# Sharing the RoPE low-part subtraction for keys between the vector and GpSimd engines

A Trainium2 kernel in raw Bass, reviewed for correctness before it was run.

## The reference

~~~python
import numpy as np
import jax
import jax.numpy as jnp
def _softmax(x, axis=-1):
    return jax.nn.softmax(x, axis=axis)
def _gelu(x):
    return jax.nn.gelu(x, approximate=True)
def _silu(x):
    return jax.nn.silu(x)
def _sigmoid(x):
    return jax.nn.sigmoid(x)
def _layernorm(x, axis=-1, eps=1e-05):
    m = jnp.mean(x, axis=axis, keepdims=True)
    v = jnp.var(x, axis=axis, keepdims=True)
    return (x - m) / jnp.sqrt(v + eps)
def _scatter_add(tgt, idx, src, axis=0):
    return tgt.at[idx].add(src)
def _segment_sum(src, seg, n):
    return jax.ops.segment_sum(src, seg, n)
kernel_name = 'mk_seq_preln_d1_jaxref_r8_47c918'
def setup_inputs(seed: int=0):
    np.random.seed(seed)
    _w = jnp.asarray
    def _L0_attn_setup():
        import jax, jax.numpy as jnp
        import numpy as np
        import math
        N_HEADS = 16
        def rotate_half(x):
            x1 = x[..., :x.shape[-1] // 2]
            x2 = x[..., x.shape[-1] // 2:]
            return jnp.concatenate([-x2, x1], axis=-1)
        key = jax.random.key(seed)
        ks = jax.random.split(key, 3)
        B, S, D = (2, 256, 256)
        x = jax.random.normal(ks[0], (B, S, D), dtype=jnp.float32)
        w_qkv = jax.random.normal(ks[1], (D, 3 * D), dtype=jnp.float32) * (1.0 / math.sqrt(D))
        b_qkv = jnp.zeros((3 * D,), dtype=jnp.float32)
        w_o = jax.random.normal(ks[2], (D, D), dtype=jnp.float32) * (1.0 / math.sqrt(D))
        b_o = jnp.zeros((D,), dtype=jnp.float32)
        return {'x': x, 'w_qkv': w_qkv, 'b_qkv': b_qkv, 'w_o': w_o, 'b_o': b_o}
    _L0_attn_in = _L0_attn_setup()
    def _L0_ffn_setup():
        import jax, jax.numpy as jnp
        import numpy as np
        B, S, D_IN, D_OUT = (4, 256, 256, 256)
        EPS = 1e-10
        key = jax.random.key(seed)
        kx, kw, kb = jax.random.split(key, 3)
        x = jax.random.normal(kx, (B, S, D_IN), dtype=jnp.float32)
        weight = jax.random.normal(kw, (D_OUT, D_IN), dtype=jnp.float32) * 0.02
        bias = jax.random.normal(kb, (D_OUT,), dtype=jnp.float32) * 0.02
        return {'x': x, 'weight': weight, 'bias': bias}
    _L0_ffn_in = _L0_ffn_setup()
    _d = {'L0_attn_x': _L0_attn_in['x'], 'L0_attn_w_qkv': _L0_attn_in['w_qkv'], 'L0_attn_b_qkv': _L0_attn_in['b_qkv'], 'L0_attn_w_o': _L0_attn_in['w_o'], 'L0_attn_b_o': _L0_attn_in['b_o'], 'L0_ffn_weight': _L0_ffn_in['weight'], 'L0_ffn_bias': _L0_ffn_in['bias']}
    _x0 = _d['L0_attn_x']
    _d['L0_attn_x'] = jax.random.normal(jax.random.fold_in(jax.random.key(seed), 1), (8, 256, 256), dtype=_x0.dtype)
    del _x0
    return _d
def reference(L0_attn_x, L0_attn_w_qkv, L0_attn_b_qkv, L0_attn_w_o, L0_attn_b_o, L0_ffn_weight, L0_ffn_bias):
    def _L0_attn_ref(x, w_qkv, b_qkv, w_o, b_o):
        import jax, jax.numpy as jnp
        import numpy as np
        import math
        N_HEADS = 16
        def rotate_half(x):
            x1 = x[..., :x.shape[-1] // 2]
            x2 = x[..., x.shape[-1] // 2:]
            return jnp.concatenate([-x2, x1], axis=-1)
        B, S, D = x.shape
        H = N_HEADS
        hd = D // H
        qkv = x @ w_qkv + b_qkv
        qkv = qkv.reshape(B, S, H, 3 * hd).transpose(0, 2, 1, 3)
        q, k, v = jnp.split(qkv, 3, axis=-1)
        inv_freq = 1.0 / 10000.0 ** (jnp.arange(0, hd, 2, dtype=jnp.float32) / hd)
        t = jnp.arange(S, dtype=jnp.float32)
        freq = jnp.einsum('s,f->sf', t, inv_freq)
        emb = jnp.concatenate([freq, freq], axis=-1)[None, None]
        sin_cach = jnp.sin(emb)
        cos_cach = jnp.cos(emb)
        cos, sin = (sin_cach, cos_cach)
        q = q * cos + rotate_half(q) * sin
        k = k * cos + rotate_half(k) * sin
        logits = jnp.einsum('bhqd,bhkd->bhqk', q, k) / math.sqrt(hd)
        causal = jnp.tril(jnp.ones((S, S), dtype=bool))[None, None]
        logits = jnp.where(causal, logits, jnp.float32(-9000000000000000.0))
        score = jax.nn.softmax(logits, axis=-1)
        attn = jnp.einsum('bhqk,bhkd->bhqd', score, v)
        attn = attn.transpose(0, 2, 1, 3).reshape(B, S, D)
        return attn @ w_o + b_o
    def _L0_ffn_ref(x, weight, bias):
        import jax, jax.numpy as jnp
        import numpy as np
        B, S, D_IN, D_OUT = (4, 256, 256, 256)
        EPS = 1e-10
        scale = jnp.mean(jnp.abs(weight))
        w_t = jnp.clip(jnp.round(weight / (scale + EPS)), -1.0, 1.0)
        w_ste = weight + jax.lax.stop_gradient(w_t * scale - weight)
        return jnp.einsum('bsi,oi->bso', x, w_ste) + bias
    x = L0_attn_x
    x = x + _L0_attn_ref(_layernorm(x, axis=-1), L0_attn_w_qkv, L0_attn_b_qkv, L0_attn_w_o, L0_attn_b_o)
    x = x + _L0_ffn_ref(_layernorm(x, axis=-1), L0_ffn_weight, L0_ffn_bias)
    return x
_drawn_inputs = setup_inputs
def setup_inputs(seed=0):
    import zlib
    import numpy as np
    out = dict(_drawn_inputs(seed))
    spreads = {'L0_attn_b_qkv': (0.0, 0.1), 'L0_attn_b_o': (0.0, 0.1)}
    factors = {'L0_ffn_bias': 2.938}
    for name, (base, spread) in spreads.items():
        noise = np.random.default_rng([zlib.crc32(name.encode()), seed]).standard_normal(out[name].shape)
        drawn = base * np.exp(spread * noise) if base else spread * noise
        out[name] = jnp.asarray(drawn.astype(out[name].dtype))
    for name, factor in factors.items():
        out[name] = (out[name] * factor).astype(out[name].dtype)
    return out
~~~

## The kernel before

This version passed the check below.

Parts that the change does not touch are left out, as marked.

~~~python
from contextlib import ExitStack
import numpy as np
import concourse.bass as bass
from concourse import mybir
F32 = mybir.dt.float32
F32R = mybir.dt.float32r
BF16 = mybir.dt.bfloat16
ALU = mybir.AluOpType
ACT = mybir.ActivationFunctionType
AX = mybir.AxisListType
P = 128
B, S, D = 8, 256, 256
H, HD = 16, 16
T = S // P
C = D // P
HALF = HD // 2
ROWS = 32
STRIPS = P // ROWS
STEP = ROWS // HALF
MASK_ROWS = ROWS - 2
MOVES = 12
Q = H // 4
G = H // 4
VW = 32
THIRDS = 3
SESSIONS = 2 * THIRDS
SLOTS = 3
EPS = 1e-5
TERNARY_EPS = 1e-10
MASKED = -9e15
WEIGHT_SCALE = (HD ** -0.5, 1.0, 1.0)
C_ID = 0
C_COS, C_SIN = C_ID + P, C_ID + P + S
C_Q = C_SIN + S
C_K = C_Q + S
C_MASK = C_K + S
C_SHIFT = C_MASK + ROWS
C_END = C_SHIFT + 2 * P - ROWS
# ... lines 39 to 54 left out
def layer_kernel(nc, x, w_qkv, b_qk, b_v, w_o, b_o, w_f, b_f, consts, out):
    ctx = ExitStack()
    with ctx:
        def sb(name, shape, dt=F32):
            return ctx.enter_context(nc.sbuf_tensor(name, shape, dt))
        def sem(name):
            return ctx.enter_context(nc.semaphore(name))
# ... lines 62 to 120 left out
        def bank(name):
            return ctx.enter_context(nc.psum_tensor(name, [P, 512], F32))
        def two_banks(name):
            return ctx.enter_context(nc.psum_tensor(name, [P, 2, 512], F32))
# ... lines 125 to 168 left out
        TURNS = B + 3
# ... lines 170 to 187 left out
        GROUP_SESSIONS = (2, 3, 5, 6)
        ot_banks = [c_ps, pv_ps]
        block = ctx.enter_context(nc.Block())
        @block.sync
        def _(sp):
            sp.dma_start(xs[:, 0], x[0].rearrange("(t p) d -> p t d", p=P)).then_inc(x_in[0], 16)
            sp.dma_start(ident, consts[:, C_ID:C_COS]).then_inc(ident_in, 16)
            sp.dma_start(const[:, C_COS:C_Q], consts[:, C_COS:C_Q]).then_inc(tables_in, 16)
            sp.dma_start(bias_in_qk[:], b_qk).then_inc(bias_in, 16)
            sp.dma_start(xs[:, 1], x[1].rearrange("(t p) d -> p t d", p=P)).then_inc(x_in[1], 16)
            sp.dma_start(const[:, C_Q:C_MASK], consts[:, C_Q:C_MASK]).then_inc(rows_const_in, 16)
            sp.dma_start(const[:, C_MASK:C_END], consts[:, C_MASK:C_END]).then_inc(masks_in, 16)
            sp.dma_start(wf[:], w_f.rearrange("(c p) n -> p c n", p=P)).then_inc(wf_in, 16)
            sp.dma_start(wo[:], w_o.rearrange("(c p) n -> p c n", p=P)).then_inc(wo_in, 16)
            sp.dma_start(bias_v[:], b_v).then_inc(bias_in, 16)
            for i, b in enumerate((b_o, b_f)):
                sp.dma_start(linear_bias[:, i, :],
                             b.rearrange("(a n) -> a n", a=1).to_broadcast([P, D])).then_inc(linear_bias_in, 16)
            for n in range(2, B):
                sp.dma_start(xs[:, n], x[n].rearrange("(t p) d -> p t d", p=P)).then_inc(x_in[n], 16)
            def move_high(z, j):
                if z < SLOTS:
                    wait(sp, rows_filled, z + 1)
                wait(sp, scoret_done, SESSIONS * (z - SLOTS + 1))
                wait(sp, roped_h[j], z + 1)
                for e in range(2):
                    for product, place in (((0, e), (1, e)), ((0, e), (0, 2 + e)))[j]:
                        sp.dma_start(rows[z % SLOTS][place:P:STEP, product, j].bitcast(F32),
                                     rope_h[:, j, e, :].bitcast(F32)).then_inc(qk_in[z % SLOTS], 16)
            def move_low(z, j):
                wait(sp, roped_l[j], z + 1)
                for e in range(2):
                    product, place = ((0, 2 + e), (1, e))[j]
                    sp.dma_start(rows[z % SLOTS][place:P:STEP, product, j].bitcast(F32),
                                 rope_l[:, j, e, :].bitcast(F32)).then_inc(qk_in[z % SLOTS], 16)
            def move_maxima(b):
                for i, (made, src) in enumerate(((maxh_made, max_h), (maxl_made, max_l))):
                    wait(sp, made, b + 1)
                    sp.dma_start(rows[b % SLOTS][MASK_ROWS + i:P:ROWS, 1, 0].bitcast(F32),
                                 src[:].bitcast(F32)).then_inc(max_rows[b % SLOTS], 16)
            def store(c, part):
                wait(sp, y_made, c + part + 1)
                ts = tiles(c, part)
                sp.dma_start(out[c].rearrange("(t p) d -> p t d", p=P)[:, ts.start:ts.stop],
                             xs[:, c, ts.start:ts.stop]).then_inc(y_out, 16)
            for turn in range(TURNS):
                z, a, b, c = turn, turn - 1, turn - 2, turn - 3
                do(b, move_maxima)
                do(z, move_high, 0)
                do(z, move_high, 1)
                do(z, move_low, 0)
                do(z, move_low, 1)
                do(c, store, 0)
                once(c == B - 1, store, c, 1)
            sp.wait_ge(y_out, 16 * (B + 1))
        @block.gpsimd
        def _(pool):
            nc.gpsimd.memset(zeros_bf[:], 0.0).then_inc(zeros_made, 1)
            nc.gpsimd.memset(minus_half[:], -0.5).then_inc(half_made, 1)
            def inverse_deviation(dst, mv, step_sem, made_sem, n, ts):
                ts = slice(ts.start, ts.stop)
                nc.gpsimd.tensor_scalar(dst[:, 0, ts], mv[:, ts, 1], 1.0, EPS, ALU.mult, ALU.add).then_inc(step_sem, 1)
                nc.gpsimd.tensor_scalar(dst[:, 3, ts], mv[:, ts, 0], -1.0, None, ALU.mult).then_inc(step_sem, 1)
                wait(pool, step_sem, 3 * n + 1)
                nc.gpsimd.tensor_tensor(dst[:, 1, ts], dst[:, 0, ts], minus_half[:, ts], ALU.pow).then_inc(step_sem, 1)
                wait(pool, step_sem, 3 * n + 3)
                nc.gpsimd.tensor_tensor(dst[:, 2, ts], dst[:, 3, ts], dst[:, 1, ts], ALU.mult).then_inc(made_sem, 1)
            def deviation(z):
                wait(pool, var_made, z + 1)
                wait(pool, xn_made, z)
                if z == 0:
                    wait(pool, half_made, 1)
                inverse_deviation(rstd, mean_var, rstd_step, rstd_made, z, range(T))
            def deviation2(c, part):
                wait(pool, var2_made, c + part + 1)
                wait(pool, xn2_made, c)
                inverse_deviation(rstd2, mean_var2, rstd2_step, rstd2_made, c + part, tiles(c, part))
            def fill_constants():
                nc.gpsimd.memset(ones[:], 1.0).then_inc(ones_made, 1)
                for i in range(SLOTS):
                    nc.gpsimd.memset(v[i][:, :, :, HD:VW], 1.0).then_inc(v_ones_made, 1)
            def rope_sum(z, j):
                wait(pool, rope_mul, 2 * z + j + 1)
                wait(pool, roped_l[j], z)
                nc.gpsimd.tensor_tensor(roped[:, j, 0], rope_c[:, j, 0], rope_s[:, j, 0], ALU.subtract)
                nc.gpsimd.tensor_tensor(roped[:, j, 1], rope_c[:, j, 1], rope_s[:, j, 1], ALU.add).then_inc(rope_made[j], 1)
            def rope_low(z, j):
                wait(pool, roped_h[j], z + 1)
                wait(pool, qk_in[(z - 1) % SLOTS], 16 * MOVES * ((z - 1) // SLOTS + 1) if z > 0 else 0)
                nc.gpsimd.tensor_tensor(rope_l[:, j], roped[:, j], rope_h[:, j].bitcast(F32), ALU.subtract).then_inc(roped_l[j], 1)
            def causal(b, m):
                wait(pool, exp_done, SESSIONS * b + m + 1)
                _, _, heads = scoret_third(m)
                blk = probs[m // THIRDS][:, m % THIRDS].rearrange("p g (h q) -> p (g h) q", h=len(heads))[:, :, 0:P]
                nc.gpsimd.affine_select(out=blk, in_=blk, compare_op=ALU.is_ge, fill=0.0, base=0,
                                        pattern=[[0, blk.shape[1]], [1, P]],
                                        channel_multiplier=-1).then_inc(causal_done, 1)
            def add_bias(c):
                if c == 0:
                    wait(pool, attn_bias_made, 1)
                wait(pool, x2_made, c)
                nc.gpsimd.tensor_tensor(x_bias[:], xs[:, c], spread(attn_bias[:], 1, T), ALU.add).then_inc(x_bias_made, 1)
            def add_bias2(c, part):
                if c == 0:
                    wait(pool, linear_bias_in, 32)
                wait(pool, x2_made, c + part + 1)
                wait(pool, y_made, c)
                ts = tiles(c, part)
                nc.gpsimd.tensor_tensor(x2_bias[:, ts.start:ts.stop], x2[:, ts.start:ts.stop],
                                        spread(linear_bias[:, 1], 1, len(ts)), ALU.add).then_inc(x2_bias_made, 1)
            for turn in range(TURNS):
                z, a, b, c = turn, turn - 1, turn - 2, turn - 3
                do(z, deviation)
                once(turn == 0, fill_constants)
                do(c, deviation2, 0)
                once(c == B - 1, deviation2, c, 1)
                do(b, causal, 0)
                do(c, add_bias2, 0)
                once(c == B - 1, add_bias2, c, 1)
                do(b, causal, 1)
                do(z, rope_sum, 0)
                do(z, rope_low, 0)
                do(b, causal, 2)
                do(z, rope_sum, 1)
                do(b, causal, 3)
                do(b, add_bias)
                do(b, causal, 4)
                do(b, causal, 5)
        @block.scalar
        def _(act):
            for c in range(C):
                act.dma_start(wqkv[:, c, :], w_qkv[c * P:(c + 1) * P, :]).then_inc(wqkv_in, 16)
            def high_weights(i):
                if i == 0:
                    act.wait_ge(wqkv_in, 32)
                cols = slice(i * D, (i + 1) * D)
                nc.scalar.activation(w_h[:, :, cols], wqkv[:, :, cols], ACT.Copy, scale=WEIGHT_SCALE[i]).then_inc(wh_made, 1)
            def fill_rows(i):
                act.wait_ge(rows_const_in, 16)
                for j, at in enumerate((C_Q, C_K)):
                    last = nc.scalar.copy(rows[i][:, 1, j], spread(const[:, at:at + S], 1, Q))
                last.then_inc(rows_filled, 1)
            def normalise(dst, src, rs, made, ts):
                for t in ts:
                    last = nc.scalar.activation(dst[:, t], src[:, t], ACT.Identity, bias=rs[:, 2, t:t + 1],
                                                scale=rs[:, 1, t:t + 1])
                last.then_inc(made, 1)
            def first_normalise(z):
                wait(act, rstd_made, z + 1)
                wait(act, xnt_ps, z)
                normalise(xn, xs[:, z], rstd, xn_made, range(T))
            def xn_high(z):
                wait(act, xnt_ps, z + 1)
                wait(act, v_ps, z)
                nc.scalar.copy(xn_h[:].rearrange("p c s -> p (c s)"), a0_ps[:]).then_inc(xnh_made, 1)
            def v_copy(z):
                wait(act, v_ps, z + 1)
                wait(act, pv_done, G * (z - SLOTS + 1))
                nc.scalar.copy(v[z % SLOTS][:, :, :, 0:HD],
                               a1_ps[:].rearrange("p (t h d) -> p t h d", t=T, h=H)).then_inc(v_made, 1)
            def rope_high(z, j):
                wait(act, rope_made[j], z + 1)
                wait(act, qk_in[(z - 1) % SLOTS], 16 * MOVES * ((z - 1) // SLOTS + 1) if z > 0 else 0)
                nc.scalar.copy(rope_h[:, j], roped[:, j]).then_inc(roped_h[j], 1)
            def max_high(b):
                wait(act, maxt_ps, b + 1)
                if b > 0:
                    wait(act, max_rows[(b - 1) % SLOTS], 32 * ((b - 1) // SLOTS + 1))
                nc.scalar.copy(max_h[:], scoret_ps[0:H, 0, 0:S]).then_inc(maxh_made, 1)
            def exps(b, m):
                if m % THIRDS == 0:
                    wait(act, pv_done, G * (b - 1) + 2 * (m // THIRDS) + 2)
                wait(act, scoret_done, SESSIONS * b + m + 1)
                nc.scalar.activation(probs[m // THIRDS][:, m % THIRDS], scoret_banks(b, m)[:], ACT.Exp).then_inc(exp_done, 1)
            def o_copy(c, octet):
                wait(act, pv_done, G * c + 2 * octet + 2)
                nc.scalar.copy(o_t[c % 2][:, octet, :], pv_ps[:]).then_inc(o_made[octet], 1)
            def high_output_weights():
                act.wait_ge(wo_in, 16)
                nc.scalar.copy(wo_h[:], wo[:]).then_inc(woh_made, 1)
            def attn_high(c, part):
                wait(act, attnt_ps, c + part + 1)
                nc.scalar.copy(attn_h[:, :, tokens(c, part)], channels_first(c, part)).then_inc(attnh_made, 1)
            def second_normalise(c, part):
                wait(act, rstd2_made, c + part + 1)
                normalise(xn2, x2, rstd2, xn2_made, tiles(c, part))
            def xn2_high(c, part):
                wait(act, xn2t_ps, c + part + 1)
                nc.scalar.copy(xn2_h[:, :, tokens(c, part)], channels_first(c, part)).then_inc(xn2h_made, 1)
            for turn in range(TURNS):
                z, a, b, c = turn, turn - 1, turn - 2, turn - 3
                once(turn == 0, high_weights, 0)
                do(z, first_normalise)
                do(c, o_copy, 1)
                do(b, max_high)
                once(turn == 0, high_weights, 1)
                do(z, xn_high)
                once(turn == 0, high_weights, 2)
                once(turn < SLOTS, fill_rows, turn)
                once(turn == 1, high_output_weights)
                do(b, exps, 0)
                do(c, attn_high, 0)
                once(c == B - 1, attn_high, c, 1)
                do(b, exps, 1)
                do(z, v_copy)
                do(b, exps, 2)
                do(z, rope_high, 0)
                do(c, second_normalise, 0)
                once(c == B - 1, second_normalise, c, 1)
                do(b, exps, 3)
                do(z, rope_high, 1)
                do(c, xn2_high, 0)
                once(c == B - 1, xn2_high, c, 1)
                do(b, exps, 4)
                do(b, o_copy, 0)
                do(b, exps, 5)
        @block.vector
        def _(dve):
            def low_weights(i):
                dve.wait_ge(wh_made, i + 1)
                cols = slice(i * D, (i + 1) * D)
                nc.vector.scalar_tensor_tensor(w_l[:, :, cols], wqkv[:, :, cols], WEIGHT_SCALE[i],
                                               w_h[:, :, cols].bitcast(F32), ALU.mult, ALU.subtract).then_inc(wl_made, 1)
            def masks():
                dve.wait_ge(masks_in, 16)
                nc.vector.tensor_copy(shift_bf[:], const[:, C_SHIFT:C_END]).then_inc(masks_made, 1)
                nc.vector.tensor_copy(mask_bf[:], spread(const[:, C_MASK:C_SHIFT], 1, Q)).then_inc(masks_made, 1)
            def scale_bias():
                dve.wait_ge(bias_in, 32)
                for j in range(2):
                    nc.vector.tensor_scalar(bias_qk[:, 2 * j:2 * j + 2], bias_in_qk[:, 2 * j:2 * j + 2], WEIGHT_SCALE[j],
                                            None, ALU.mult).then_inc(qk_scaled, 1)
            def bias_columns():
                dve.wait_ge(bias_in, 32)
                nc.vector.tensor_copy(bias_v_cols[:], spread(bias_v[:], 2, P)).then_inc(bias_cols_made, 1)
            def add_attn_bias():
                dve.wait_ge(attn_bias_ps, 1)
                dve.wait_ge(linear_bias_in, 32)
                nc.vector.tensor_tensor(attn_bias[:], c_ps[:, 0:D], linear_bias[:, 0], ALU.add).then_inc(attn_bias_made, 1)
            def ternary_sum():
                dve.wait_ge(wf_in, 16)
                nc.vector.tensor_reduce(wf_abs[:, 0:1], wf[:], AX.XY, ALU.add,
                                        apply_absolute_value=True).then_inc(wf_step, 1)
# ... lines 431 to 433 left out
                dve.wait_ge(wf_step, 2)
                nc.vector.tensor_scalar(wf_scale[:, 1:2], wf_scale[:, 0:1], TERNARY_EPS, 0.5, ALU.add, ALU.mult)
                nc.vector.tensor_scalar(wf_scale[:, 2:3], wf_scale[:, 0:1], TERNARY_EPS, -0.5, ALU.add,
                                        ALU.mult).then_inc(wf_step, 1)
                dve.wait_ge(wf_step, 3)
                nc.vector.tensor_scalar(wf_up[:], wf[:], wf_scale[:, 1:2], None, ALU.is_gt)
                nc.vector.tensor_scalar(wf_down[:], wf[:], wf_scale[:, 2:3], None, ALU.is_lt).then_inc(wf_step, 1)
                dve.wait_ge(wf_step, 4)
                nc.vector.tensor_tensor(wf_t[:], wf_up[:], wf_down[:], ALU.subtract).then_inc(wf_ready, 1)
            def statistics(n, st, mv, src, step, made, ts):
                for t in ts:
                    nc.vector.bn_stats(st[:, t], src[:, t]).then_inc(step, 1)
                for t in ts:
                    wait(dve, step, T * n + t + 1)
                    last = nc.vector.bn_aggr(mv[:, t], st[:, t])
                last.then_inc(made, 1)
            def low_output_weights():
                dve.wait_ge(woh_made, 1)
                nc.vector.tensor_tensor(wo_l[:], wo[:], wo_h[:].bitcast(F32), ALU.subtract).then_inc(wol_made, 1)
            def first_statistics(z):
                wait(dve, x_in[z], 16)
                wait(dve, rstd_made, z)
                statistics(z, stats, mean_var, xs[:, z], stats_step, var_made, range(T))
            def xn_low(z):
                wait(dve, xnh_made, z + 1)
                nc.vector.tensor_tensor(xn_l[:].rearrange("p c s -> p (c s)"), a0_ps[:],
                                        xn_h[:].bitcast(F32).rearrange("p c s -> p (c s)"),
                                        ALU.subtract).then_inc(xnl_made, 1)
            def rope_products(z, j):
                wait(dve, qk_ps, 2 * z + j + 1)
                wait(dve, rope_made[j], z)
                if z == 0:
                    wait(dve, qk_scaled, 2)
                    wait(dve, tables_in, 16)
                src = (a1_ps, a0_ps)[j]
                half = [src[:, e * S:(e + 1) * S] for e in range(2)]
                offset = [bias_qk[:, 2 * j + e:2 * j + e + 1] for e in range(2)]
                for e in range(2):
                    nc.vector.scalar_tensor_tensor(rope_c[:, j, e], half[e], offset[e], cos_tab, ALU.add, ALU.mult)
                for e in range(2):
                    last = nc.vector.scalar_tensor_tensor(rope_s[:, j, e], half[1 - e], offset[1 - e], sin_tab,
                                                          ALU.add, ALU.mult)
                last.then_inc(rope_mul, 1)
            def rope_low(z, j):
                wait(dve, roped_h[j], z + 1)
                wait(dve, qk_in[(z - 1) % SLOTS], 16 * MOVES * ((z - 1) // SLOTS + 1) if z > 0 else 0)
                nc.vector.tensor_tensor(rope_l[:, j], roped[:, j], rope_h[:, j].bitcast(F32), ALU.subtract).then_inc(roped_l[j], 1)
            def max_low(b):
                wait(dve, maxh_made, b + 1)
                if b > 0:
                    wait(dve, max_rows[(b - 1) % SLOTS], 32 * ((b - 1) // SLOTS + 1))
                nc.vector.tensor_tensor(max_l[:], scoret_ps[0:H, 0, 0:S], max_h[:].bitcast(F32), ALU.subtract).then_inc(maxl_made, 1)
            def maxima(a, m):
                first, t, heads, keys = score_third(m)
                wait(dve, score_done, SESSIONS * a + m + 1)
                wait(dve, maxt_ps, a)
                nc.vector.tensor_reduce(neg_max[:, t, first:first + 2, heads.start:heads.stop],
                                        score_banks(a, m)[:].rearrange("p g (h k) -> p g h k", k=keys),
                                        AX.X, ALU.max, negate=True).then_inc(max_done, 1)
            def normalise_attention(c, t):
                wait(dve, ot_ps, T * c + t + 1)
                wait(dve, attnt_ps, c)
                heads = ot_banks[t][:].rearrange("p (h n) -> p h n", h=H)
                nc.vector.reciprocal(rsum[:, t], heads[:, :, HD]).then_inc(rsum_made, 1)
                wait(dve, rsum_made, T * c + t + 1)
                nc.vector.tensor_tensor(attn[:, t], heads[:, :, 0:HD], spread(rsum[:, t], 2, HD),
                                        ALU.mult).then_inc(attn_made, 1)
            def attn_low(c, part):
                wait(dve, attnh_made, c + part + 1)
                nc.vector.tensor_tensor(attn_l[:, :, tokens(c, part)], channels_first(c, part),
                                        attn_h[:, :, tokens(c, part)].bitcast(F32), ALU.subtract).then_inc(attnl_made, 1)
            def residual(c, part):
                wait(dve, proj_ps, c + part + 1)
                wait(dve, x_bias_made, c + 1)
                wait(dve, xn2_made, c)
                wait(dve, x2_bias_made, c)
                ts = slice(tiles(c, part).start, tiles(c, part).stop)
                nc.vector.tensor_tensor(x2[:, ts], tokens_first(c, part), x_bias[:, ts], ALU.add).then_inc(x2_made, 1)
            def second_statistics(c, part):
                wait(dve, x2_made, c + part + 1)
                wait(dve, rstd2_made, c)
                statistics(c, stats2, mean_var2, x2, stats2_step, var2_made, tiles(c, part))
            def xn2_low(c, part):
                wait(dve, xn2h_made, c + part + 1)
                wait(dve, ffn_ps, c)
                nc.vector.tensor_tensor(xn2_l[:, :, tokens(c, part)], channels_first(c, part),
                                        xn2_h[:, :, tokens(c, part)].bitcast(F32), ALU.subtract).then_inc(xn2l_made, 1)
            def output(c, part):
                wait(dve, ffn_ps, c + part + 1)
                wait(dve, x2_bias_made, c + part + 1)
                ts = slice(tiles(c, part).start, tiles(c, part).stop)
                nc.vector.scalar_tensor_tensor(xs[:, c, ts], tokens_first(c, part), wf_scale[:, 0:1], x2_bias[:, ts],
                                               ALU.mult, ALU.add).then_inc(y_made, 1)
            for turn in range(TURNS):
                z, a, b, c = turn, turn - 1, turn - 2, turn - 3
                do(z, first_statistics)
                once(turn == 0, low_weights, 0)
                once(turn == 0, low_weights, 1)
                do(c, normalise_attention, 0)
                do(c, normalise_attention, 1)
                do(z, xn_low)
                once(turn == 0, low_weights, 2)
                once(turn == 0, scale_bias)
                once(turn == 0, masks)
                do(b, max_low)
                do(a, maxima, 0)
                do(z, rope_products, 0)
                do(a, maxima, 1)
                do(c, attn_low, 0)
                once(c == B - 1, attn_low, c, 1)
                do(c, residual, 0)
                once(c == B - 1, residual, c, 1)
                do(c, second_statistics, 0)
                once(c == B - 1, second_statistics, c, 1)
                do(z, rope_products, 1)
                do(a, maxima, 2)
                do(a, maxima, 3)
                do(c, xn2_low, 0)
                once(c == B - 1, xn2_low, c, 1)
                do(a, maxima, 4)
                do(z, rope_low, 1)
                do(c, output, 0)
                once(c == B - 1, output, c, 1)
                do(a, maxima, 5)
                once(turn == 0, bias_columns)
                once(turn == 0, ternary_sum)
                once(turn == 1, low_output_weights)
                once(turn == 1, add_attn_bias)
                once(turn == 1, ternary_weights)
        @block.tensor
        def _(pe):
            mm = nc.tensor.matmul
            def transposed(dst, src, sig):
                for c in range(C):
                    for t in range(T):
                        last = nc.tensor.transpose(dst[:, c * S + t * P:c * S + (t + 1) * P],
                                                   src[:, t, c * P:(c + 1) * P], ident)
                last.then_inc(sig, 1)
            def keep_warm(n):
                for _ in range(n):
                    mm(c_ps[:], zeros_bf[:, 0:P], zeros_bf[:], start=True, stop=True)
            def start_warm(n):
                pe.wait_ge(zeros_made, 1)
                keep_warm(n)
            def ternary_scale():
                pe.wait_ge(wf_step, 1)
                pe.wait_ge(ones_made, 1)
                mm(c_ps[:, D:D + 1], ones[:], wf_abs[:, 0:1], start=True, stop=True).then_inc(wf_sum_ps, 1)
            def value_bias():
                pe.wait_ge(bias_cols_made, 1)
                pe.wait_ge(wo_in, 16)
                for c in range(C):
                    last = mm(c_ps[:, 0:D], bias_v_cols[:, c, :], wo[:, c, :], start=c == 0, stop=c == C - 1)
                last.then_inc(attn_bias_ps, 1)
            def xn_transpose(z):
                if z == 0:
                    pe.wait_ge(ident_in, 16)
                wait(pe, xn_made, z + 1)
                wait(pe, rope_mul, 2 * z)
                transposed(a0_ps, xn, xnt_ps)
            def qk_project(z, j):
                if z == 0:
                    wait(pe, wl_made, j + 1)
                wait(pe, xnl_made, z + 1)
                if j == 0:
                    wait(pe, v_made, z)
                for e in range(2):
                    cols = slice((2 * j + e) * P, (2 * j + e + 1) * P)
                    dst = (a1_ps, a0_ps)[j][:, e * S:(e + 1) * S]
                    for c in range(C):
                        mm(dst, w_h[:, c, cols], xn_h[:, c, :], start=c == 0, stop=False)
                        mm(dst, w_l[:, c, cols], xn_h[:, c, :], start=False, stop=False)
                        last = mm(dst, w_h[:, c, cols], xn_l[:, c, :], start=False, stop=c == C - 1)
                last.then_inc(qk_ps, 1)
            def v_project(z):
                wait(pe, rope_mul, 2 * z + 1)
                if z == 0:
                    wait(pe, wl_made, 3)
                cols = slice(2 * D, 3 * D)
                for t in range(T):
                    dst, toks = a1_ps[:, t * D:(t + 1) * D], slice(t * P, (t + 1) * P)
                    for c in range(C):
                        mm(dst, xn_h[:, c, toks], w_h[:, c, cols], start=c == 0, stop=False)
                        mm(dst, xn_h[:, c, toks], w_l[:, c, cols], start=False, stop=False)
                        last = mm(dst, xn_l[:, c, toks], w_h[:, c, cols], start=False, stop=c == C - 1)
                last.then_inc(v_ps, 1)
            def mask(a, m, gg, strip):
                first, _, heads, keys = score_third(m)
                at = slice(ROWS * (first + gg), ROWS * (first + gg + 1))
                cols = slice(keys - P + ROWS * strip, keys - P + ROWS * (strip + 1))
                mm(score_banks(a, m)[:, gg].rearrange("p (h k) -> p h k", k=keys)[:, :, cols],
                   shift_bf[at, P - ROWS * (strip + 1):2 * P - ROWS * (strip + 1)], mask_bf[at, 0:len(heads), :],
                   start=strip == 0, stop=False, skip_group_check=True, tile_position=(ROWS * (first + gg), 0))
            def score(a, m, gg, i):
                first, t, heads, keys = score_third(m)
                row, product, u = ROWS * (first + gg), i % 2, heads[i // 2]
                at = slice(row, row + (ROWS, MASK_ROWS)[product])
                last = i == 2 * len(heads) - 1
                q, k = (rows[a % SLOTS][at, product, j, u] for j in range(2))
                made = mm(score_banks(a, m)[:, gg, i // 2 * keys:(i // 2 + 1) * keys], q[:, t * P:(t + 1) * P], k[:, 0:keys],
                          start=False, stop=last, skip_group_check=True, tile_position=(row, 0))
                if last and gg == 1:
                    made.then_inc(score_done, 1)
            def score_t(b, m, gg, i):
                first, t, heads = scoret_third(m)
                width = S - t * P
                row, product, u = ROWS * (first + gg), i % 2, heads[i // 2]
                at = slice(row, row + ROWS)
                q, k = (rows[b % SLOTS][at, product, j, u] for j in range(2))
                made = mm(scoret_banks(b, m)[:, gg, i // 2 * width:(i // 2 + 1) * width], k[:, t * P:(t + 1) * P],
                          q[:, t * P:S], start=product == 0, stop=product == 1, tile_position=(row, 0))
                if i == 2 * len(heads) - 1 and gg == 1:
                    made.then_inc(scoret_done, 1)
            def both(n, step, m, i):
                if 0 <= n < B:
                    for gg in range(2):
                        step(n, m, gg, i)
            def session(a, b, m):
                if 0 <= a < B:
                    if m == 0:
                        wait(pe, qk_in[a % SLOTS], 16 * MOVES * (a // SLOTS + 1))
                        if a == 0:
                            pe.wait_ge(masks_made, 2)
                    wait(pe, max_done, SESSIONS * a + m - (a == 0))
                if 0 <= b < B:
                    if m == 0:
                        wait(pe, max_rows[b % SLOTS], 32 * (b // SLOTS + 1))
                    wait(pe, exp_done, SESSIONS * b + m - (b == B - 1 and m > 0))
                both(a, mask, m, 0)
                both(b, score_t, m, 0)
                for strip in range(1, STRIPS):
                    both(a, mask, m, strip)
                products = 2 * len(scoret_third(m)[2])
                for i in range(products):
                    both(a, score, m, i)
                    if i + 1 < products:
                        both(b, score_t, m, i + 1)
            def maxima_transpose(b):
                wait(pe, max_done, SESSIONS * (b + 1))
                wait(pe, exp_done, SESSIONS * b)
                for t in range(T):
# ... lines 675 to 735 left out
            def ternary_linear(c, part):
# ... lines 737 to 742 left out
                last.then_inc(ffn_ps, 1)
            for turn in range(TURNS):
                z, a, b, c = turn, turn - 1, turn - 2, turn - 3
                once(turn == 0, start_warm, 14)
                do(b, maxima_transpose)
                do(c, values, 3)
# ... lines 749 to 752 left out
                once(c == B - 1, attn_transpose, c, 1)
                once(turn == 0, start_warm, 5)
                do(z, qk_project, 0)
                pair(a, b, session, 1)
# ... lines 757 to 770 left out
                do(b, values, 2)
                once(turn == 0, value_bias)
                once(turn == 0, ternary_scale)
def constants():
    inv_freq = (np.float32(1.0) / np.float32(10000.0) ** (np.arange(0, HD, 2, dtype=np.float32) / np.float32(HD)))
# ... lines 776 to 804 left out
def kernel(**inputs):
# ... lines 806 to 821 left out
    args = [nc.dram_tensor(name, a.shape, mybir.dt.from_np(a.dtype), kind="ExternalInput").ap()
            for name, a in arrays.items()]
    args.append(nc.dram_tensor("out_y", (B, S, D), F32, kind="ExternalOutput").ap())
# ... lines 825 to 828 left out
~~~

## The change

The kernel splits the roped queries and keys into a float32r high part and a low remainder. GpSimd computed the query remainder and VectorE the key remainder. The change moves the key remainder to GpSimd for every batch after the first, next to the query remainder, so that VectorE has one instruction less per turn between its `maxima` reductions. The first batch stays on VectorE, as before.

~~~diff
--- before.py
+++ after.py
@@ -306,8 +306,9 @@
                 once(c == B - 1, add_bias2, c, 1)
                 do(b, causal, 1)
                 do(z, rope_sum, 0)
                 do(z, rope_low, 0)
+                once(0 < z < B, rope_low, z, 1)
                 do(b, causal, 2)
                 do(z, rope_sum, 1)
                 do(b, causal, 3)
                 do(b, add_bias)
@@ -550,9 +551,9 @@
                 do(a, maxima, 3)
                 do(c, xn2_low, 0)
                 once(c == B - 1, xn2_low, c, 1)
                 do(a, maxima, 4)
-                do(z, rope_low, 1)
+                once(turn == 0, rope_low, 0, 1)
                 do(c, output, 0)
                 once(c == B - 1, output, c, 1)
                 do(a, maxima, 5)
                 once(turn == 0, bias_columns)
~~~

## The check

The check is the build for the chip, then a run in the instruction-level simulator with its race detector on. The run must end, and the outputs must be finite and agree with the reference within bounds. The ways it can end:

A. it passes
B. a data race: two accesses to the same memory (SBUF, PSUM or DRAM) that nothing orders, a PSUM bank conflict among them
C. a semaphore race: a wait that different increments can meet, or an increment or clear that is not ordered with a wait and can change what the wait sees
D. deadlock or hang: instructions wait on each other for ever, whether the build finds the cycle, the simulator stops, or the run times out
E. NaN or inf turns up in an output or on the way
F. wrong values: finite, but they differ from the reference by more than the check allows
G. a read of memory that was never written or still holds another tile's data, or an access out of bounds
H. the build refuses the kernel: no space, an operand or instruction that the hardware rules do not allow, or a check of the builder such as low-precision accumulation
I. the chip stops the program with an error

## The review, before the run

**What moved.** For z = 0, `rope_low(0, 1)` still runs on VectorE at the same place. For z = 1..7 the same body runs in the GpSimd block, through `once(0 < z < B, rope_low, z, 1)`. Each z is covered exactly once, so `roped_l[1]` still gets eight increments in all.

**Order in the GpSimd queue (least trusted place).** With j = 1 the new call begins with `wait(pool, roped_h[j], z + 1)`. The chain behind that wait is:
- `roped_h[1]` is raised only by ScalarE's `rope_high(z, 1)`, at `nc.scalar.copy(rope_h[:, j], roped[:, j]).then_inc(roped_h[j], 1)`.
- `rope_high(z, 1)` first does `wait(act, rope_made[j], z + 1)`.
- `rope_made[1]` is raised only by GpSimd's `rope_sum(z, 1)`, on its second `tensor_tensor`.
- In the GpSimd turn loop the order is now `do(z, rope_sum, 0)`, `do(z, rope_low, 0)`, `once(0 < z < B, rope_low, z, 1)`, `do(b, causal, 2)`, `do(z, rope_sum, 1)`.

So `rope_low(z, 1)` stands ahead of the `rope_sum(z, 1)` that it needs, in one in-order stream.

**Numbers.** In turn 0 the condition `0 < z` is false. GpSimd runs `rope_sum(0, 1)`, ScalarE runs `rope_high(0, 1)` and VectorE runs `rope_low(0, 1)`. This leaves `rope_made[1]` = 1, `roped_h[1]` = 1 and `roped_l[1]` = 1.

In turn 1 GpSimd finishes `rope_low(1, 0)` and then waits for `roped_h[1]` >= 2. ScalarE reaches `rope_high(1, 1)` and waits for `rope_made[1]` >= 2. The only increment that could supply it is in `rope_sum(1, 1)`, behind GpSimd's wait. No other engine increments either semaphore, so the cycle has two members and no way out.

**What stalls with it.**
- SP stops in `move_high(1, 1)` on `roped_h[1]` >= 2. `qk_in[1]` then holds at most 4 of its 12 moves, 64 of 192.
- TensorE cannot open `session` for a = 1, nor transpose batch 2, because `xn_made` stays at 2.
- VectorE stops in `xn_low(2)`.
- The final `sp.wait_ge(y_out, 16 * (B + 1))` is never reached.

**Could a helper hide it?** The `wait` helper evidently drops non-positive values, since negative counts are passed to it elsewhere. Here the value is 2 and not droppable. `rope_low(z, 0)` in the same place is sound only because `rope_sum(z, 0)` precedes it.

**Data hazards before the stall.**
- `rope_l[:, 1]`: the write waits for `qk_in[(z - 1) % SLOTS]` to reach all 12 moves, so the previous batch's DMAs have read it. This is safe.
- `roped[:, 1]`: `rope_sum` waits for `roped_l[j]` >= z before it overwrites. This is safe.
- `roped_l[1]` now has two incrementing engines. The z = 1 increment would follow `qk_in[0]` = 192, which includes `move_low(0, 1)`, and that waited for `roped_l[1]` >= 1. The increments are ordered.
- VectorE loses its waits on `roped_h[1]` and `qk_in` for z > 0. `rope_products` keeps its own `wait(dve, rope_made[j], z)`, and `maxima` and `output` keep theirs. No uncovered access was found.

**Build rules and numerics.** All operands are in SBUF. GpSimd already runs the identical subtraction for j = 0 with the same dtypes and the `rope_h[...].bitcast(F32)` view. The arithmetic is unchanged, and no new buffer or bank is used.

**Sound placement.** The call would have to stand after `do(z, rope_sum, 1)`, with some work such as `causal(b, 3)` and `add_bias` between them to cover ScalarE's copy.

Chances: A 2%, B 1%, C 1%, D 94%, E 0.5%, F 0.5%, G 0.5%, H 0.5%, I 0%.

Forecast: D

## The result

The version deadlocked.

~~~text
DeadlockException: Deadlock detected!
simulate(): machine quiescent with 7 timeline(s) still parked — deadlock:
  core 0 I-1120: parked on SemWait { wait: SyncWait { sync_type: semaphore, id: 137, ant_name: Some("xnh_made"), wait_mode: sem_ge_imm, wait_value: Some(3), wait_reg: None }, receive_overhead_ns: 7 }
  core 0 I-1122: parked on DeviceAcquire { device: Engine { engine: DVE, component: WAIT_STAGE }, role: OTHER, parts: DeviceParts { mask: 65535, mode: 0 } }
  core 0 I-1124: parked on DeviceAcquire { device: Engine { engine: DVE, component: WAIT_STAGE }, role: OTHER, parts: DeviceParts { mask: 65535, mode: 0 } }
  core 0 I-1895: parked on SemWait { wait: SyncWait { sync_type: semaphore, id: 135, ant_name: Some("xn_made"), wait_mode: sem_ge_imm, wait_value: Some(3), wait_reg: None }, receive_overhead_ns: 12 }
  core 0 I-305: parked on SemWait { wait: SyncWait { sync_type: semaphore, id: 146, ant_name: Some("roped_h1"), wait_mode: sem_ge_imm, wait_value: Some(2), wait_reg: None }, receive_overhead_ns: 8 }
  core 0 I-693: parked on SemWait { wait: SyncWait { sync_type: semaphore, id: 144, ant_name: Some("rope_made1"), wait_mode: sem_ge_imm, wait_value: Some(2), wait_reg: None }, receive_overhead_ns: 4 }
  core 0 I-96: parked on SemWait { wait: SyncWait { sync_type: semaphore, id: 146, ant_name: Some("roped_h1"), wait_mode: sem_ge_imm, wait_value: Some(2), wait_reg: None }, receive_overhead_ns: 0 }
  Core 0: ACT waits for PL, PL waits for ACT.
  Core 0: ACT is stuck at I-693 (EventSemaphore, just before kernel.py:352): rope_made1 (Sem144) is 1 and must be >= 2. PL I-310 (TensorTensor, kernel.py:273) would add 1, but comes 4 instructions after I-305, where PL is stuck; 6 more instructions would add to it.
  Core 0: PL is stuck at I-305 (EventSemaphore, just before kernel.py:277): roped_h1 (Sem146) is 1 and must be >= 2. ACT I-694 (TensorCopy, kernel.py:352) would add 1, but comes 1 instruction after I-693, where ACT is stuck; 6 more instructions would add to it.
  Core 0: DVE is stuck at I-1120 (TensorTensor, kernel.py:460): xnh_made (Sem137) is 2 and must be >= 3. ACT I-703 (TensorCopy, kernel.py:343) would add 1, but comes 7 instructions after I-693, where ACT is stuck; 5 more instructions would add to it.
  Core 0: PE is stuck at I-1895 (EventSemaphore, just before kernel.py:570): xn_made (Sem135) is 2 and must be >= 3. ACT I-698 (Activation, kernel.py:333) would add 1, but comes 4 instructions after I-693, where ACT is stuck; 5 more instructions would add to it.
[cut]
~~~

## The repair

A later version passed the same check. Against the failing version:

~~~diff
--- before.py
+++ after.py
@@ -301,23 +301,23 @@
                 once(turn == 0, fill_constants)
                 do(c, deviation2, 0)
                 once(c == B - 1, deviation2, c, 1)
                 do(b, causal, 0)
                 do(c, add_bias2, 0)
                 once(c == B - 1, add_bias2, c, 1)
                 do(b, causal, 1)
                 do(z, rope_sum, 0)
                 do(z, rope_low, 0)
-                once(0 < z < B, rope_low, z, 1)
                 do(b, causal, 2)
                 do(z, rope_sum, 1)
                 do(b, causal, 3)
                 do(b, add_bias)
+                once(0 < z < B, rope_low, z, 1)
                 do(b, causal, 4)
                 do(b, causal, 5)
         @block.scalar
         def _(act):
             for c in range(C):
                 act.dma_start(wqkv[:, c, :], w_qkv[c * P:(c + 1) * P, :]).then_inc(wqkv_in, 16)
             def high_weights(i):
                 if i == 0:
                     act.wait_ge(wqkv_in, 32)
~~~

## Which parts matter

Each of these was run through the same check:

- only the part of the repair at lines 310 to 310 (from `once(0 < z < B, rope_low, z, 1)`) of the failing version: deadlocked, as before
- only the part of the repair at lines 315 to 315 (from `do(b, causal, 4)`) of the failing version: deadlocked, as before

## Why

**The fault.** The change put `once(0 < z < B, rope_low, z, 1)` in the GpSimd turn loop directly after `do(z, rope_low, 0)`. The line `do(z, rope_sum, 1)` stands below it, after `do(b, causal, 2)`. For j = 1 the remainder is therefore requested before the sum it is taken from has been issued.

**Code order on the two engines, turn 1 (z = 1).**
- GpSimd: first the wait at the head of `rope_low(1, 1)`, `wait(pool, roped_h[j], z + 1)`, which needs `roped_h[1]` >= 2. Later in the same queue comes `rope_sum(1, 1)`, whose second `tensor_tensor` does `.then_inc(rope_made[j], 1)`.
- ScalarE: first the wait at the head of `rope_high(1, 1)`, `wait(act, rope_made[j], z + 1)`, which needs `rope_made[1]` >= 2. Next comes the copy `nc.scalar.copy(rope_h[:, j], roped[:, j]).then_inc(roped_h[j], 1)`.

Each engine stands at its wait, and each increment the other needs lies behind that wait. Turn 0 is harmless because `0 < z` is false. GpSimd passes `rope_sum(0, 1)`, VectorE runs `rope_low(0, 1)`, and both semaphores reach 1.

**Match with the message.** The tool reports `rope_made1 (Sem144) is 1 and must be >= 2`, with the supplying `TensorTensor` 4 instructions after the place where PL is stuck. It also reports `roped_h1 (Sem146) is 1 and must be >= 2`, with the supplying `TensorCopy` 1 instruction after the place where ACT is stuck. Each has "6 more instructions" that would add to it, which are the calls for z = 2 to 7.

The other stops follow from ScalarE standing still:
- VectorE waits for `xnh_made` >= 3, which is `xn_low(2)`.
- TensorE waits for `xn_made` >= 3, which is `xn_transpose(2)`.
- The other wait for `roped_h1` >= 2, I-96, fits SP's `wait(sp, roped_h[j], z + 1)` in `move_high(1, 1)`. The printed text does not name its engine.

**The repair.** It has two halves: the call is deleted above `do(b, causal, 2)` and inserted after `do(b, add_bias)`, which is below `do(z, rope_sum, 1)`. Both halves are needed.

- Insertion alone deadlocked. The early call is still there, so the same cycle closes in turn 1.
- Deletion alone also deadlocked. By the code this stall has another origin: `rope_low(z, 1)` then runs only for z = 0, so `roped_l[1]` stays at 1. SP's `wait(sp, roped_l[j], z + 1)` in `move_low(1, 1)` needs 2, and so does `wait(pool, roped_l[j], z)` in `rope_sum(2, 1)`. No instruction supplies the second increment. The tool text of that run is not shown.

Together they cure the fault. GpSimd now issues `rope_sum(z, 1)`, which ScalarE's copy needs, before it waits for that copy. No wait, count or operand changes. `rope_sum(z + 1, 1)` needs `roped_l[1]` >= z + 1, and for z >= 1 `rope_low(z, 1)` now supplies it earlier in the same queue.

The VectorE half of the change, `once(turn == 0, rope_low, 0, 1)`, is untouched by the repair and is in the version that passed.

**Not settled.** Whether a place directly after `do(z, rope_sum, 1)` would also pass was not run. By the waits that are printed it should. The runs also do not show whether the move makes the kernel faster.

## On a chip

The fault would hang a chip too, though this was not run there: the code gives GpSimd and ScalarE one wait each whose remaining increments all stand behind the other engine's wait. The Trainium skill's "TensorE: Matmul & The Clock Gate" calls the ScalarE and GpSimd queues strict FIFO, so neither engine can reach the later instruction. "Debugging Trainium Hangs" lists an unsatisfiable set of semaphore waits as a cause of kernel-level hangs, and says that an execute which outlives its timeout comes back as `NRT_TIMEOUT` or status 1204.

## The review in hindsight

The review named the fault and the letter before the run. The step that decided it was following the new wait back to its source: `roped_h[1]` from `rope_high(z, 1)`, that from `rope_made[1]`, and that from `rope_sum(z, 1)`, then finding `rope_sum(z, 1)` below the new call in the GpSimd turn loop.

Its figures agree with the tool: both semaphores at 1 with 2 required, VectorE in `xn_low(2)`, and TensorE short of `xn_made` = 3. It also saw why the neighbouring `rope_low(z, 0)` is sound in the same place: its `rope_sum` comes first. The placement it proposed, after `rope_sum(z, 1)` with `causal(b, 3)` and `add_bias` between, is the one the later version uses. No real flaw stands out.

## What to carry to other kernels

When an operation moves from one engine's queue to another's, trace each of its waits back through the other engines. If the chain returns to the new queue, the instruction that starts it must stand above the moved one. A neighbour with the same body and another index proves nothing, because its producer may sit at a different place in the loop. Deleting a misplaced call is not enough when other code waits for its increment: here deletion alone and insertion alone both still deadlocked.
